# A change to a kernel

A Trainium2 kernel in raw Bass. Each change is traced through the code before it is run; then its result is given, and at the end why.

## The inputs

From the reference program:

~~~python
kernel_name = 'mk_perceiver_d4_seqx_r4_7e44f1'
~~~

The reference program's inputs, by name, type and shape:

~~~text
x: float32 [4, 256, 256]
ctx_1024: float32 [4, 4096, 256]
L0_xattn_Wq: float32 [256, 256]
L0_xattn_Wk: float32 [256, 256]
L0_xattn_Wv: float32 [256, 256]
L0_xattn_Wo: float32 [256, 256]
L0_xattn_q_norm_w: float32 [16]
L0_xattn_k_norm_w: float32 [16]
L0_attn_time_maa_x: float32 [256]
L0_attn_time_maa_w: float32 [256]
L0_attn_time_maa_k: float32 [256]
L0_attn_time_maa_v: float32 [256]
L0_attn_time_maa_r: float32 [256]
L0_attn_time_maa_g: float32 [256]
L0_attn_time_maa_w1: float32 [256, 160]
L0_attn_time_maa_w2: float32 [5, 32, 256]
L0_attn_time_decay: float32 [256]
L0_attn_time_decay_w1: float32 [256, 64]
L0_attn_time_decay_w2: float32 [64, 256]
L0_attn_time_faaaa: float32 [16, 16]
L0_attn_W_r: float32 [256, 256]
L0_attn_W_k: float32 [256, 256]
L0_attn_W_v: float32 [256, 256]
L0_attn_W_g: float32 [256, 256]
L0_attn_W_o: float32 [256, 256]
L0_attn_ln_gamma: float32 [256]
L0_attn_ln_beta: float32 [256]
L0_ffn_gate_w: float32 [64, 256]
L0_ffn_w_gate: float32 [64, 192, 256]
L0_ffn_w_up: float32 [64, 192, 256]
L0_ffn_w_down: float32 [64, 256, 192]
L1_xattn_Wq: float32 [256, 256]
L1_xattn_Wkv: float32 [256, 512]
L1_xattn_Wo: float32 [256, 256]
L1_xattn_rel_bias: float32 [32, 16]
L1_attn_r1_w: float32 [256, 128]
L1_attn_r1_b: float32 [128]
L1_attn_ln_g: float32 [128]
L1_attn_ln_b: float32 [128]
L1_attn_r2_w: float32 [128, 6]
L1_attn_r2_b: float32 [6]
L1_attn_temp: float32 [1]
L1_attn_route_bias: float32 [6]
L1_attn_W1: float32 [6, 256, 384]
L1_attn_b1: float32 [6, 384]
L1_attn_W2: float32 [6, 384, 256]
L1_attn_b2: float32 [6, 256]
L1_ffn_Wg: float32 [16, 256]
L1_ffn_W1: float32 [16, 256, 256]
L1_ffn_b1: float32 [16, 256]
L1_ffn_W2: float32 [16, 256, 256]
L1_ffn_b2: float32 [16, 256]
L1_ffn_W3: float32 [16, 256, 256]
L1_ffn_b3: float32 [16, 256]
L2_xattn_Wq: float32 [256, 256]
L2_xattn_Wk: float32 [256, 256]
L2_xattn_Wv: float32 [256, 256]
L2_xattn_Wo: float32 [256, 256]
L2_attn_W_in: float32 [3072, 256]
L2_attn_b_in: float32 [3072]
L2_attn_W_out: float32 [256, 1024]
L2_attn_b_out: float32 [256]
L2_ffn_ln_g: float32 [256]
L2_ffn_ln_b: float32 [256]
L2_ffn_wq: float32 [256, 256]
L2_ffn_wk: float32 [256, 256]
L2_ffn_wv: float32 [256, 256]
L2_ffn_wo: float32 [256, 256]
L2_ffn_gate_w: float32 [8, 256]
L2_ffn_w1: float32 [8, 256, 1024]
L2_ffn_b1: float32 [8, 1024]
L2_ffn_w2: float32 [8, 1024, 256]
L2_ffn_b2: float32 [8, 256]
L3_xattn_Wq: float32 [256, 256]
L3_xattn_bq: float32 [256]
L3_xattn_Wk: float32 [256, 256]
L3_xattn_bk: float32 [256]
L3_xattn_Wv: float32 [256, 256]
L3_xattn_bv: float32 [256]
L3_xattn_Wp: float32 [256, 256]
L3_xattn_bp: float32 [256]
L3_attn_W_u: float32 [256, 256]
L3_attn_b_u: float32 [256]
L3_attn_W_g: float32 [256, 256]
L3_attn_b_g: float32 [256]
L3_attn_A: float32 [256, 256]
L3_attn_Bm: float32 [256, 256]
L3_attn_Cm: float32 [256, 256]
L3_attn_D: float32 [256]
L3_ffn_W1: float32 [1024, 256]
L3_ffn_b1: float32 [1024]
L3_ffn_W2: float32 [256, 1024]
L3_ffn_b2: float32 [256]
L3_ffn_scale: float32 []
~~~

## The kernel

This version passes the check below. Parts that the changes do not touch are left out, as marked.

~~~python
from contextlib import ExitStack, contextmanager
import math
import concourse.bass as bass
from concourse import mybir
F32 = mybir.dt.float32
BF16 = mybir.dt.bfloat16
ALU = mybir.AluOpType
ACT = mybir.ActivationFunctionType
AX = mybir.AxisListType
P = 128
B, T, C = 4, 256, 256
N = B * T
TT = N // P
CT = C // P
S = 4096
KT = S // P
KC = 512
BANK = 512
H, D = 16, 16
HT = P // D
class Core:
    def __init__(self, nc, ctx, dram):
        self.nc, self.ctx, self.dram = nc, ctx, dram
        sb = lambda name, shape, dt=F32: ctx.enter_context(nc.sbuf_tensor(name, shape, dt))
        self.x = sb("x_tok", [P, TT, C])
        self.xn = sb("xn_tok", [P, TT, C])
        self.xnT = sb("xn_feat", [P, CT, N])
        self.ident = sb("ident", [P, P])
        self.ones = sb("ones", [P, P])
        self.identb = sb("identb", [P, P], BF16)
        self.fold = sb("fold", [P, 32])
# ... lines 32 to 37 stand in the diff
            return ctx.enter_context(self.nc.sbuf_tensor(f"t{self.count}", shape, dt))
        return tensor
@contextmanager
def phase(core, *names):
    nc = core.nc
    core.count += 1
    sems = [nc.alloc_semaphore(f"p{core.count}_{n}") for n in names]
# ... lines 45 to 48 left out
def chain(engine, sem):
    count = [0]
    def link(instruction):
        count[0] += 1
        instruction.then_inc(sem, 1)
        engine.wait_ge(sem, count[0])
    return link
def load(core, pairs):
    with phase(core, "landed") as (block, landed):
        @block.sync
        def _(sp):
            for dst, src in pairs:
                sp.dma_start(dst, src).then_inc(landed, 16)
            sp.wait_ge(landed, 16 * len(pairs))
def ktiles(ap):
    return ap.rearrange("(k p) n -> p k n", p=P)
def layer_norm(core, src, dst, dstT, loads=(), eps=1e-5, gain=None, shift=None, bias=None,
               constants=()):
    nc, ps = core.nc, core.ps
    with ExitStack() as c:
        sb = core.allocator(c)
        stats, mv, rstd = sb([P, TT, 6]), sb([P, TT, 2]), sb([P, TT])
        with phase(core, "landed", "stats_done", "agg", "var_ready", "root_done", "rstd_done", "norm_done",
# ... lines 72 to 74 left out
            def _(sp):
                for d, s in loads:
                    sp.dma_start(d, s).then_inc(landed, 16)
                if loads:
                    sp.wait_ge(landed, 16 * len(loads))
# ... lines 80 to 96 left out
                def _(pool):
                    link = chain(pool, set_done)
                    for d, value in constants:
                        link(nc.gpsimd.memset(d, value))
            if bias is not None:
                @block.gpsimd
                def _(pool):
                    pool.wait_ge(landed, 16 * len(loads))
                    for t in range(TT):
                        pool.wait_ge(norm_done, t + 1)
                        nc.gpsimd.tensor_tensor(src[:, t, :], src[:, t, :], bias, ALU.add)
            @block.tensor
            def _(pe):
                for t in range(TT):
                    pe.wait_ge(norm_done, t + 1)
                    for k in range(CT):
                        nc.tensor.transpose(ps[:, CT * (t // 4) + k, (t % 4) * P:(t % 4 + 1) * P],
                                            dst[:, t, k * P:(k + 1) * P], core.ident[:, :]).then_inc(turned, 1)
# ... lines 115 to 129 left out
def linear_features(core, w, x, kt, mt, finish, engine="scalar", cols=N):
    nc, ps = core.nc, core.ps
# ... lines 132 to 150 left out
def linear_tokens(core, x, w, kt, m, finish, engine="vector", tiles=TT):
    nc, ps = core.nc, core.ps
# ... lines 153 to 170 left out
def add_to_residual(core):
    return lambda t, product: core.nc.vector.tensor_tensor(core.x[:, t, :], product, core.x[:, t, :], ALU.add)
def setup(core):
    nc, d = core.nc, core.dram
    load(core, [(core.ident[:, :], d["c_ident"]), (core.block16[:, :], d["c_block16"]),
                (core.fold[:, :], d["c_fold"]),
                (core.x[:, :, :], d["x"].rearrange("b (t p) c -> p (b t) c", p=P))])
    with phase(core) as (block,):
        @block.vector
        def _(dve):
            nc.vector.memset(core.ones[:, :], 1.0)
            nc.vector.tensor_copy(core.identb[:, :], core.ident[:, :])
def store(core, out):
    nc = core.nc
    with phase(core, "stored") as (block, stored):
        @block.sync
        def _(sp):
            sp.dma_start(out.rearrange("b (t p) c -> p (b t) c", p=P), core.x[:, :, :]).then_inc(stored, 16)
            sp.wait_ge(stored, 16)
def l3_ffn(core):
    nc, d, ps = core.nc, core.dram, core.ps
    HID = 1024
    MT = HID // P
    with ExitStack() as c:
        sb = core.allocator(c)
# ... lines 196 to 210 left out
        layer_norm(core, core.x, core.xn, core.xnT, loads=[
            (w1[:, :, :], ktiles(d["L3_ffn_W1"])), (w2[:, :, :], ktiles(d["L3_ffn_W2"])),
            (b1[:, :], d["L3_ffn_b1"]), (b2[:, :], d["L3_ffn_b2"]),
            (scale[:, :], d["L3_ffn_scale"]),
            (rowmask[:, :, 0], d["c_eye4"]), (blockmask[:, :], d["c_block4"])], bias=b2[:, :])
        tok = lambda b, first: xnd[b, first:first + 8, :].rearrange("(i two) c -> i two c", two=2)[:, 0, :]
        with phase(core, "out_tok", "in_tok", "w") as (block, out_tok, in_tok, w):
            @block.sync
            def _(sp):
                sp.dma_start(xnd.rearrange("b (t p) c -> p (b t) c", p=P), core.xn[:, :, :]).then_inc(out_tok, 16)
# ... lines 221 to 245 left out
            def _(pe):
                for b in range(B):
                    for k in range(CT):
                        mm = nc.tensor.matmul(ps[0:4, b, 0:T], od1[:, b, k, :], core.xnT[:, k, b * T:(b + 1) * T],
                                              start=k == 0, stop=k == CT - 1)
                mm.then_inc(ready, 1)
            @block.scalar
            def _(act):
                act.wait_ge(ready, 1)
                nc.scalar.copy(p1[:, :].rearrange("p (b t) -> p b t", b=B), ps[0:4, 0:4, 0:T])
# ... lines 256 to 269 left out
            def _(act):
                for i, (m, b) in enumerate(tiles):
                    act.wait_ge(product_ready, i + 1)
                    nc.scalar.activation(h[:, m, b * T:(b + 1) * T], ps[:, i % 8, 0:T], ACT.Gelu,
                                         bias=b1[:, m:m + 1]).then_inc(bank_free, 1)
# ... lines 275 to 284 left out
            def _(act):
                act.wait_ge(ready, 1)
                nc.scalar.copy(g[:, :].rearrange("p (b t) -> p b t", b=B), ps[0:16, 0:4, 0:T])
# ... lines 288 to 297 left out
            def _(dve):
                for t in range(TT):
                    dve.wait_ge(product_ready, t + 1)
                    nc.vector.tensor_tensor(core.x[:, t, :], ps[:, t, 0:C], core.x[:, t, :], ALU.add)
def l3_attn(core):
    nc, d, ps = core.nc, core.dram, core.ps
    LEVELS = int(math.log2(T))
    with ExitStack() as c:
        sb = core.allocator(c)
# ... lines 307 to 311 left out
        layer_norm(core, core.x, core.xn, core.xnT, loads=[
            (wu[:, :, :], ktiles(d["L3_attn_W_u"])), (wg[:, :, :], ktiles(d["L3_attn_W_g"])),
            (wb[:, :, :], ktiles(d["L3_attn_Bm"])), (wc[:, :, :], ktiles(d["L3_attn_Cm"])),
            (bu[:, :], d["L3_attn_b_u"]), (bg[:, :], d["L3_attn_b_g"]), (dd[:, :], d["L3_attn_D"]),
            (power[0][:, 0, :, :], ktiles(d["L3_attn_A"])), (power[0][:, 1, :, :], ktiles(d["L3_attn_AT"]))], bias=dd[:, :])
# ... lines 317 to 323 left out
            def _(dve):
                for k in range(CT):
                    nc.vector.tensor_tensor(u[:, k, :], u[:, k, :], gate[:, k, :], ALU.mult)
# ... lines 327 to 370 left out
def l3_xattn(core):
    nc, d, ps = core.nc, core.dram, core.ps
    CH = KC // P
    with ExitStack() as c:
        sb = core.allocator(c)
# ... lines 376 to 387 left out
        layer_norm(core, core.x, core.xn, core.xnT, loads=[
            (wq[:, :, :], ktiles(d["L3_xattn_Wq"])), (wp[:, :, :], ktiles(d["L3_xattn_Wp"])),
            (wkv[:, :, :], ktiles(d["L3_xattn_Wkv"])),
            (bq[:, :], d["L3_xattn_bq"]), (bp[:, :], d["L3_xattn_bp"]), (bkv[:, :], d["L3_xattn_bkv"])],
            bias=bp[:, :])
# ... lines 393 to 433 left out
        pairs = [(ch, i) for ch in range(S // KC) for i in range(CH // 2)]
        with phase(core) as (block,):
            @block.gpsimd
            def _(pool):
                nc.gpsimd.memset(v[:, :, :, :, P:P + 1], 1.0)
        with nc.Fori(0, B) as b:
            names = ["landed_even", "landed_odd", "product_ready", "k_biased", "max_done", "centred", "exp_done",
                     "sum_done", "inverted", "k_ready", "v_ready", "kv_done"]
            with phase(core, *names) as (block, landed_even, landed_odd, product_ready, k_biased, max_done, centred,
                                         exp_done, sum_done, inverted, k_ready, v_ready, kv_done):
                landed = (landed_even, landed_odd)
# ... lines 445 to 515 left out
                def _(pool):
                    for j in range(len(pairs)):
                        pool.wait_ge(max_done, j + 1)
                        nc.gpsimd.tensor_tensor(h2(ek[:, j % 4]), h2(ek[:, j % 4]), spread2(ksmall[:, 0, j % 2]),
                                                ALU.subtract).then_inc(centred, 1)
# ... lines 521 to 558 left out
def l0_attn(core):
    nc, d, ps = core.nc, core.dram, core.ps
    FIVE, TM, TD = 5, 32, 64
    EPS = 1e-5 * 8 ** 2
    with ExitStack() as c:
        sb = core.allocator(c)
# ... lines 565 to 568 left out
        with ExitStack() as c2:
# ... lines 570 to 577 left out
            layer_norm(core, core.x, core.xn, core.xnT, loads=[
# ... lines 579 to 581 left out
                (decay[:, :], d["L0_attn_decay"]), (u[:, :], d["L0_attn_u"]),
                (gamma[:, :], d["L0_attn_gamma"]), (beta[:, :], d["L0_attn_beta"]),
                (sel[:, :, :], d["c_sel"]), (wo[:, :, :], ktiles(d["L0_attn_W_o"]))]
                + [(proj[:, i, :, :], ktiles(d["L0_attn_W_" + n])) for i, n in enumerate("rkvg")])
            seq = lambda tile, f: tile[:, f, :].rearrange("p (b t) -> p b t", b=B)
            with phase(core, "w") as (block, w):
                @block.vector
                def _(dve):
                    link = chain(dve, w)
                    for f in range(CT):
                        x = seq(core.xnT, f)
                        nc.vector.tensor_tensor(seq(xx, f)[:, :, 1:], x[:, :, 0:T - 1], x[:, :, 1:], ALU.subtract)
                        link(nc.vector.tensor_scalar(seq(xx, f)[:, :, 0:1], x[:, :, 0:1], -1.0, None, ALU.mult))
                        nc.vector.scalar_tensor_tensor(out=mixed[:, f, :], in0=xx[:, f, :], scalar=maa[:, 0, f:f + 1],
                                                       in1=core.xnT[:, f, :], op0=ALU.mult, op1=ALU.add)
# ... lines 597 to 607 left out
                def _(act):
                    for part, width in ((0, P), (1, TM)):
                        for n in range(2):
                            act.wait_ge(ready, 2 * part + n + 1)
                            nc.scalar.activation(m[0:width, part, n * BANK:(n + 1) * BANK],
                                                 ps[0:width, 2 * part + n, :], ACT.Tanh)
            def mix(i):
                base, part = (TM * i, 0) if i < 4 else (0, 1)
                with phase(core, "ready", "w") as (block, ready, w):
                    @block.tensor
                    def _(pe):
                        for f in range(CT):
                            for n in range(2):
                                nc.tensor.matmul(ps[:, 2 * f + n, :], w2[base:base + TM, part, f * P:(f + 1) * P],
                                                 m[base:base + TM, part, n * BANK:(n + 1) * BANK],
                                                 start=True, stop=True, tile_position=(base, 0)).then_inc(ready, 1)
# ... lines 624 to 672 left out
            def _(dve):
                for f in range(CT):
                    nc.vector.scalar_tensor_tensor(out=bonus[:, f, :], in0=r[:, f, :], scalar=u[:, f:f + 1],
                                                   in1=k[:, f, :], op0=ALU.mult, op1=ALU.mult)
                nc.vector.memset(scan[:, :, :, 0:1], 0.0)
        linear_block(core, core.block16, bonus, lambda f, n, q: nc.vector.tensor_tensor(
            at(y, f, n), q, at(v, f, n), ALU.mult), "vector")
        units = [(f, n, i) for f in range(CT) for n in range(2) for i in range(D)]
# ... lines 681 to 711 left out
            def _(pool):
                for j, (f, n, i) in enumerate(units):
                    pool.wait_ge(bank_free, j + 1)
                    if j >= 1:
                        pool.wait_ge(summed, j)
                    nc.gpsimd.tensor_tensor(at(y, f, n), at(y, f, n), prod[:, j % 3, :], ALU.add).then_inc(summed, 1)
# ... lines 718 to 721 left out
            def _(dve):
                for f in range(CT):
                    nc.vector.tensor_tensor(y[:, f, :], t1[:, f, :], t1[:, f, :], ALU.mult)
# ... lines 725 to 728 left out
            def _(act):
                for f in range(CT):
                    nc.scalar.activation(bonus[:, f, :], bonus[:, f, :], ACT.Sqrt).then_inc(root, 1)
# ... lines 732 to 743 left out
    nc, ps = core.nc, core.ps
# ... lines 745 to 747 left out
        def _(pe):
            for i, (f, n) in enumerate(tiles):
                nc.tensor.matmul(ps[:, i, :], w[:, :], x[:, f, n * BANK:(n + 1) * BANK], start=True,
                                 stop=True).then_inc(ready, 1)
# ... lines 752 to 759 left out
def pick_top(core, dve, link, scores, left, top, few):
    nc = core.nc
    for t in range(TT):
        last = nc.vector.max(top[:, t, :], scores[:, t, :])
# ... lines 764 to 766 left out
    for t in range(TT):
        last = nc.vector.match_replace(left[:, t, :], top[:, t, :], scores[:, t, :], -2.0)
    link(last)
def expert_bias(core, weights, bias, e):
    nc, ps = core.nc, core.ps
    with ExitStack() as c:
        wT = core.allocator(c)([e, N])
        with phase(core, "turned", "copied", "ready") as (block, turned, copied, ready):
# ... lines 775 to 784 left out
            def _(act):
                for half in range(2):
                    act.wait_ge(turned, 4 * half + 4)
                    nc.scalar.copy(wT[:, half * BANK:(half + 1) * BANK], ps[0:e, half, :]).then_inc(copied, 1)
            @block.vector
            def _(dve):
                for t in range(TT):
                    dve.wait_ge(ready, t // 2 * 2 + 2)
                    nc.vector.tensor_tensor(core.x[:, t, :], ps[:, 2 + t // 2, (t % 2) * C:(t % 2 + 1) * C],
                                            core.x[:, t, :], ALU.add)
def l0_ffn(core):
    nc, d, ps = core.nc, core.dram, core.ps
    E, F, PICK = 64, 192, 8
    with ExitStack() as c:
        sb = core.allocator(c)
        gate = sb([P, CT, E])
        s, left, weights = sb([P, TT, E]), sb([P, TT, E]), sb([P, TT, E])
        top, small = sb([P, TT, 8]), sb([P, 3, TT, 1])
        layer_norm(core, core.x, core.xn, core.xnT, loads=[(gate[:, :, :], ktiles(d["L0_ffn_gate_w"]))])
        linear_tokens(core, core.xnT, gate, CT, E, lambda t, q: nc.vector.tensor_copy(s[:, t, :], q))
        spread = lambda i: small[:, i].to_broadcast([P, TT, E])
        with phase(core, "centred", "exp_done", "w") as (block, centred, exp_done, w):
            @block.vector
            def _(dve):
                link = chain(dve, w)
                link(nc.vector.tensor_reduce(small[:, 0, :, 0], s[:, :, :], AX.X, ALU.max))
                nc.vector.tensor_tensor(s[:, :, :], s[:, :, :], spread(0), ALU.subtract).then_inc(centred, 1)
# ... lines 812 to 819 left out
                link(nc.vector.tensor_scalar(left[:, :, :], left[:, :, :], -1.0, None, ALU.is_le))
                link(nc.vector.tensor_tensor(weights[:, :, :], s[:, :, :], left[:, :, :], ALU.mult))
                nc.vector.tensor_tensor(weights[:, :, :], weights[:, :, :], spread(2), ALU.mult)
            @block.scalar
# ... lines 824 to 950 stand in the diff
    FT = F // P
    with ExitStack() as c:
        sb = core.allocator(c)
        r1w, r2w = sb([P, CT, HR]), sb([HR, E])
        rows = sb([P, HR])
# ... lines 956 to 958 left out
        hr, hn, hT = sb([P, TT, HR]), sb([P, TT, HR]), sb([P, N])
        s, left, weights = sb([P, TT, PAD]), sb([P, TT, PAD]), sb([P, TT, E])
        top, small = sb([P, TT, 8]), sb([P, 3, TT, 1])
# ... lines 962 to 965 left out
        layer_norm(core, core.x, core.xn, core.xnT, loads=[
            (r1w[:, :, :], ktiles(d["L1_attn_r1_w"])), (r2w[:, :], d["L1_attn_r2_w"]), (rows[:, :], d["L1_attn_r1_b"]),
            (lng[:, :], d["L1_attn_ln_g"]), (lnb[:, :], d["L1_attn_ln_b"]), (r2b[:, :], d["L1_attn_r2_b"]),
            (route_bias[:, :], d["L1_attn_route_bias"]), (temp[:, :], d["L1_attn_temp"]),
            (b1[:, :, :], d["L1_attn_b1"]), (b2[:, :], d["L1_attn_b2"]),
            (w1[0][:, :, :], ktiles(d["L1_attn_W1"][0])), (w2[0][:, :, :], ktiles(d["L1_attn_W2"][0]))])
        linear_tokens(core, core.xnT, r1w, CT, HR, lambda t, q: nc.vector.tensor_tensor(
            hr[:, t, :], q, rows[:, :], ALU.add))
        with phase(core, "w", "var_ready", "root_done", "norm_done", "turned", "gelu_done", "logits", "exp_done",
# ... lines 975 to 977 left out
            def _(dve):
# ... lines 979 to 987 left out
                for t in range(TT):
                    nc.vector.tensor_scalar(hn[:, t, :], hr[:, t, :], mv[:, t, 0:1], rstd[:, t:t + 1],
                                            ALU.subtract, ALU.mult).then_inc(norm_done, 1)
# ... lines 991 to 1029 left out
        with nc.Fori(0, E // 2) as q:
            with phase(core, "w_b", "refilled", "up_ready", "h_ready", "down_ready", "down_used") as (
                    block, w_b, refilled, up_ready, h_ready, down_ready, down_used):
                units = [(e, m, n) for e in range(2) for m in range(FT) for n in range(2)]
# ... lines 1034 to 1081 left out
def l1_ffn(core):
    nc, d, ps = core.nc, core.dram, core.ps
    E, G, I, PICK, PICKG, ROUTE = 16, 4, 256, 4, 2, 2.5
    IT, GP = I // P, 16
    with ExitStack() as c:
        sb = core.allocator(c)
        gate = sb([P, CT, E])
        s, masked, left, weights = (sb([P, TT, E]) for _ in range(4))
        gs, gleft = sb([P, TT, GP]), sb([P, TT, GP])
        top, small = sb([P, TT, 8]), sb([P, TT, 1])
# ... lines 1092 to 1094 left out
        gate_h, h = sb([P, 2, BANK]), sb([P, 2, IT, N])
        layer_norm(core, core.x, core.xn, core.xnT, loads=[
            (gate[:, :, :], ktiles(d["L1_ffn_Wg"])), (b1[:, :, :], d["L1_ffn_b1"]), (b3[:, :, :], d["L1_ffn_b3"]),
            (b2[:, :], d["L1_ffn_b2"]),
            (w13[0][:, :, :, :], d["L1_ffn_W13"][0]), (w2[0][:, :, :], ktiles(d["L1_ffn_W2"][0]))])
# ... lines 1100 to 1187 left out
    nc, ps = core.nc, core.ps
    total = sum(w for _, w in spans)
    with ExitStack() as c:
        sb = core.allocator(c)
# ... lines 1192 to 1264 left out
def l2_attn(core):
    nc, d, ps = core.nc, core.dram, core.ps
    HD = 64
    M = H * HD // P
    with ExitStack() as c:
        sb = core.allocator(c)
        w_in, w_out = sb([P, CT, 3 * H * HD]), sb([P, M, C])
        b_qk, b_v, b_out = sb([P, 2 * M]), sb([P, H * HD]), sb([P, C])
        cos, sin, turn = sb([P, T]), sb([P, T]), sb([P, P])
# ... lines 1274 to 1277 left out
        layer_norm(core, core.x, core.xn, core.xnT, loads=[
            (w_in[:, :, :], ktiles(d["L2_attn_W_in"])), (w_out[:, :, :], ktiles(d["L2_attn_W_out"])),
            (b_qk[:, :], d["L2_attn_b_qk"]), (b_v[:, :], d["L2_attn_b_v"]), (b_out[:, :], d["L2_attn_b_out"]),
            (cos[:, :], d["c_cos64"]), (sin[:, :], d["c_sin64"]), (turn[:, :], d["c_turn64"]),
            (causal_wide[:, :], d["c_causal"])])
        with phase(core, "w") as (block, w):
            @block.vector
            def _(dve):
                nc.vector.tensor_copy(identb[:, :], core.ident[:, :])
                nc.vector.tensor_copy(causal[:, :], causal_wide[:, :])
                nc.vector.tensor_scalar(b_qk[:, 0:M], b_qk[:, 0:M], HD ** -0.5, None, ALU.mult)
                for t in range(TT):
                    nc.vector.tensor_tensor(core.x[:, t, :], core.x[:, t, :], b_out[:, :], ALU.add)
# ... lines 1291 to 1361 left out
                def _(pe):
                    for t in range(2):
                        for m in range(M):
                            mm = nc.tensor.matmul(ps[:, t, 0:C], o[:, m, t * P:(t + 1) * P], w_out[:, m, :],
                                                  start=m == 0, stop=m == M - 1)
                        mm.then_inc(ready, 1)
                @block.vector
                def _(dve):
                    for t in range(2):
                        dve.wait_ge(ready, t + 1)
                        x = core.x[:, bass.ds(2 * b + t, 1), :]
                        nc.vector.tensor_tensor(x, ps[:, t:t + 1, 0:C], x, ALU.add)
def l2_ffn(core):
    nc, d, ps = core.nc, core.dram, core.ps
    NH, HD, E, FD, TPE = 32, 8, 8, 1024, 64
    FT = FD // P
    with ExitStack() as c:
        sb = core.allocator(c)
# ... lines 1380 to 1393 left out
                def _(pool):
                    nc.gpsimd.memset(vz[:, :, :, :], 0.0)
# ... lines 1396 to 1520 left out
def project_first(core, wq, queries, q_rope, scale, wk, wv, context, keys, v, k_rope):
    nc, ps = core.nc, core.ps
    rope = q_rope is not None
    with ExitStack() as c_:
        sb = core.allocator(c_)
# ... lines 1526 to 1533 left out
        with phase(core, *names) as (block, ctx_a, ctx_b, tab_a, tab_b, product, high_done, rest_done, middle_done,
# ... lines 1535 to 1537 left out
            QC, C_ALL = N // KC, N // KC + S // KC
# ... lines 1539 to 1700 left out
        self.core, self.w, self.w_v, self.v, self.source, self.dest = core, w, w_v, v, source, dest
# ... lines 1702 to 1710 left out
        self.ctx_in, self.tab_in, self.stored = (ctx_a, ctx_b), (tab_a, tab_b), (stored_a, stored_b)
        self.chunks, self.units = S // KC, CT * S // KC
# ... lines 1713 to 1727 left out
        for slot in range(2):
# ... lines 1729 to 1732 left out
        mm = self.core.nc.tensor.matmul(self.out, self.w[:, k, f * P:(f + 1) * P], self.ctx[:, c % 2, k, :],
                                        start=k == 0, stop=k == CT - 1)
# ... lines 1735 to 1822 left out
    for part, (first, count) in enumerate(K_RUNS):
        src = keys[part, h * D:(h + 1) * D, :].unsqueeze(0).to_broadcast([count, D, S])
# ... lines 1825 to 1828 left out
def attend_context(core, keys, v, qstack, kstack, bias, att, coming=None):
    nc, ps = core.nc, core.ps
# ... lines 1831 to 1845 left out
        sb = core.allocator(c)
# ... lines 1847 to 2084 left out
                def _(pool):
                    for u in range(new.units):
                        if rope:
                            new.rotate(pool, u)
                        new.low_parts(pool, u)
def output_product(core, att, attT, wo, b, moved=None, first=None):
    nc, ps = core.nc, core.ps
# ... lines 2092 to 2096 left out
            def _(sp):
                queries, keys, qstack, kstack = first
                sp.dma_start(qstack[0:SHIFT], queries).then_inc(landed, 16)
                load_keys(sp, keys, kstack, 0, landed)
                sp.wait_ge(landed, 16 * (1 + KEY_DMAS))
# ... lines 2102 to 2115 left out
        def _(act):
            act.wait_ge(turned, 1)
            nc.scalar.copy(attT[:, :, :], ps[:, 0:CT, 0:T]).then_inc(copied, 1)
            if moved:
                nc.scalar.copy(moved[1][:, CUT:CUT2], moved[0][:, CUT:CUT2])
        if moved:
            @block.gpsimd
            def _(pool):
                nc.gpsimd.tensor_copy(moved[1][:, CUT2:], moved[0][:, CUT2:])
# ... lines 2125 to 2132 left out
def attend_by_key(core, keys, v, qstack, kstack, att, coming=None):
    nc, ps = core.nc, core.ps
# ... lines 2135 to 2138 left out
        sb = core.allocator(c)
# ... lines 2140 to 2289 left out
                def _(pool):
                    for u in range(new.units):
                        new.low_parts(pool, u)
def context_attention(core, prefix, by_key=False, scale=1.0, rope=False, bias=False):
    nc, d = core.nc, core.dram
    queries, keys = d["scratch_q"], d["scratch_k"]
    with ExitStack() as c:
        sb = core.allocator(c)
# ... lines 2298 to 2305 left out
        if rope:
            qw, kw, turn, eps = sb([P, 1]), sb([P, 1]), sb([P, P]), sb([P, 1])
# ... lines 2308 to 2329 left out
            def _(sp):
                sp.dma_start(qstack[0:SHIFT], of_batch(0)[0]).then_inc(landed, 16)
                load_keys(sp, keys[0], k97, 0, landed)
                sp.wait_ge(landed, 16 * (1 + KEY_DMAS))
# ... lines 2334 to 2336 left out
def distance_bias(core, prefix, by_key, by_query):
    nc, d, ps = core.nc, core.dram, core.ps
    W = 4 * P
    HB = BANK // P
    with ExitStack() as c:
        sb = core.allocator(c)
        table, onehot, rows, mirror = sb([32, H]), sb([32, W]), sb([H, W]), sb([P, P])
# ... lines 2344 to 2367 left out
            def _(act):
                act.wait_ge(ready, 1)
                nc.scalar.copy(rows[:, :], ps[0:H, 0, :]).then_inc(copied, 1)
                for n, (i, g) in enumerate(banks):
                    act.wait_ge(key_ready, n + 1)
                    nc.scalar.copy(by_key[:, i, g * HB:(g + 1) * HB, :], ps[:, 4 + n % 4, :]).then_inc(key_copied, 1)
# ... lines 2374 to 2384 left out
            def _(dve):
                for n, (i, g) in enumerate(banks):
                    dve.wait_ge(query_ready, n + 1)
                    nc.vector.tensor_copy(by_query[:, i, g * HB:(g + 1) * HB, :],
                                          ps[:, n % 4, :]).then_inc(query_copied, 1)
# ... lines 2390 to 2395 left out
def lay_out(i):
    import numpy as np
    cont = np.ascontiguousarray
    T_ = lambda a: cont(np.swapaxes(a, -1, -2))
    col = lambda a: cont(a.reshape(-1, P).T)
    spread = lambda a: cont(np.broadcast_to(a.reshape(1, -1), (P, a.size)))
    again = lambda a: np.concatenate([a, a[:1]], 0)
# ... lines 2403 to 2415 left out
    o["L0_attn_maa"] = cont(np.stack([col(i["L0_attn_time_maa_" + n]) for n in "xwkvrg"], 1))
    o["L0_attn_w1"] = i["L0_attn_time_maa_w1"]
    o["L0_attn_w2"] = i["L0_attn_time_maa_w2"].reshape(-1, C)
    o["L0_attn_wd1"], o["L0_attn_wd2"] = i["L0_attn_time_decay_w1"], i["L0_attn_time_decay_w2"]
    o["L0_attn_decay"], o["L0_attn_u"] = col(i["L0_attn_time_decay"]), col(i["L0_attn_time_faaaa"])
    o["L0_attn_gamma"], o["L0_attn_beta"] = col(i["L0_attn_ln_gamma"]), col(i["L0_attn_ln_beta"])
# ... lines 2422 to 2433 stand in the diff
    o["L1_attn_r1_b"] = spread(i["L1_attn_r1_b"])
    o["L1_attn_ln_g"], o["L1_attn_ln_b"] = col(i["L1_attn_ln_g"]), col(i["L1_attn_ln_b"])
    for n in ("r2_b", "route_bias", "temp"):
        a = i["L1_attn_" + n].reshape(1, -1)
        o["L1_attn_" + n] = cont(np.broadcast_to(a, (P, a.shape[1])))
    expert_col = lambda a: cont(a.reshape(a.shape[0], -1, P).transpose(2, 0, 1))
# ... lines 2440 to 2477 left out
    half = np.arange(D // 2) * 2
    for n, theta, length in (("q", 32.0, T), ("k", 1000.0, S)):
        freqs = np.float32(theta) ** (-half.astype(np.float32) / np.float32(D))
        ang = freqs[:, None] * np.arange(length, dtype=np.float32)[None, :]
        table = np.stack([np.tile(f(ang), (2 * HT, 1)) for f in (np.cos, np.sin)], 1).astype(np.float32)
# ... lines 2483 to 2496 left out
def perceiver(nc, dram, out, stages=STAGES):
    with ExitStack() as ctx:
        core = Core(nc, ctx, dram)
# ... lines 2500 to 2503 left out
def declare(nc, arrays):
    dram = {k: nc.dram_tensor("in_" + k, v.shape, mybir.dt.from_np(v.dtype), kind="ExternalInput").ap()
            for k, v in arrays.items()}
    dram["scratch_tok"] = nc.dram_tensor("scratch_tok", (B, T, C), F32, kind="Internal").ap()
# ... lines 2508 to 2514 stand in the diff
    import numpy as np
    from concourse import bacc
# ... lines 2517 to 2519 left out
    dram, out = declare(nc, arrays)
# ... lines 2521 to 2523 left out
~~~

## The check

Each version is built for the chip and then run in the instruction-level simulator with its race detector on. The run must end, and the outputs must be finite and agree with the reference within bounds. A version can fail by a data race, a semaphore race, a deadlock, NaN or inf, wrong values, a read of memory that it has not written, or a refusal by the build. The simulator fills memory that was never written with NaN and refuses most reads of bytes that still belong to an earlier tile. The race detector takes semaphore waits and drains, with what follows from them, as order. Queue order serves between TensorE's matmuls and transposes, except in the row-tile case below; on another engine it does not order a compute instruction's write after an earlier compute instruction's read, whatever the distance. It also counts as data races, when nothing orders them, two engines on one PSUM bank and 32-partition quadrant, reads included; two matmuls from different row tiles of one tiling mode into one bank and quadrant; and two Pool instructions in which different Q7 cores both read or both write the same 16 partitions, the cores being counted from each operand's start partition. A wait on an engine's compute instruction covers its earlier compute instructions. Most reads of SBUF or PSUM bytes last written under another tensor's name are refused, padding included.

## Change 1, to the kernel above

~~~diff
--- before.py
+++ after.py
@@ -32,6 +32,7 @@
         self.block16 = sb("block16", [P, P])
         self.ps = ctx.enter_context(nc.psum_tensor("banks", [P, 8, BANK], F32))
         self.count = 0
+        self.cleared = None
     def allocator(self, ctx):
         def tensor(shape, dt=F32):
             self.count += 1
@@ -824,127 +825,222 @@
             def _(act):
                 act.wait_ge(centred, 1)
                 nc.scalar.activation(s[:, :, :], s[:, :, :], ACT.Exp).then_inc(exp_done, 1)
-        sparse_experts(core, weights, E)
-def sparse_experts(core, weights, E):
+        routed_experts(core, s, left, weights, E)
+def routed_experts(core, scores, mask, weights, E):
     nc, d, ps = core.nc, core.dram, core.ps
-    HT3 = 3
-    AHEAD = 2
-    ORDER = (2, 0, 1)
+    F, PICK = 192, 8
+    FH = F // 2
+    TILES = N * PICK // P + E - 1
+    MAGIC = 12582912.0
+    XS, WS, YS, GS = 4, 4, 3, 8
+    placed_rows, made_rows = d["scratch_placed"], d["scratch_made"]
     with ExitStack() as c:
         sb = core.allocator(c)
-        wgu = [sb([P, CT, 2, HT3 * P]) for _ in range(AHEAD)]
-        wd = [sb([P, HT3, C]) for _ in range(AHEAD)]
-        shares = [sb([P, N]) for _ in range(AHEAD)]
-        gs = sb([P, 3, BANK])
-        h = sb([P, AHEAD, HT3, N])
-        wT = sb([E, N])
-        def share_loads(pair, slot):
-            return [(shares[slot][64 * i:64 * i + 64, :],
-                     d["scratch_w"][bass.ds(2 * pair + i, 1), :].to_broadcast([64, N])) for i in range(2)]
-        with phase(core, "turned", "copied", "stored", "landed") as (block, turned, copied, stored, landed):
+        below, column, expert = sb([P, P]), sb([P, 1]), sb([P, 1])
+        table = sb([1, P], mybir.dt.int32)
+        total, run, place = sb([P, TT, E]), sb([P, TT, E]), sb([P, TT, E])
+        ones, count, last, base, over = (sb([P, E]) for _ in range(5))
+        top, share = sb([P, TT, PICK]), sb([P, PICK, TT])
+        slot = sb([P, TT, PICK], mybir.dt.uint32)
+        same = sb([P, 2, TT, E])
+        w = [sb([P, CT * 2 * F + 2 * C]) for _ in range(WS)]
+        rows, rowsT = sb([P, XS, C]), sb([P, 2, CT, P])
+        gate_h, h, hT = sb([P, 2, F]), sb([P, 2, F]), sb([FH, 2, 2, P])
+        y, got = sb([P, YS, C]), sb([P, GS, C])
+        with phase(core, "landed", "counted", "w", "expert_done", "expert_row") as (
+                block, landed, counted, w_, expert_done, expert_row):
+            @block.sync
+            def _(sp):
+                sp.dma_start(below[:, :], d["c_below"]).then_inc(landed, 16)
+                sp.dma_start(column[:, :], d["c_column"]).then_inc(landed, 16)
             @block.tensor
             def _(pe):
+                pe.wait_ge(landed, 32)
+                nc.tensor.matmul(ps[:, 0, :], core.ones[:, :], mask[:, :, :], start=True, stop=True).then_inc(counted, 1)
+                nc.tensor.matmul(ps[:, 1, :], below[:, :], mask[:, :, :], start=True, stop=True).then_inc(counted, 1)
+                pe.wait_ge(expert_done, 1)
+                nc.tensor.matmul(ps[0:1, 2, 0:P], expert[:, :], core.ident[:, :], start=True,
+                                 stop=True).then_inc(expert_row, 1)
+            @block.vector
+            def _(dve):
+                link = chain(dve, w_)
+                nc.vector.memset(ones[:, :], 1.0)
+                link(nc.vector.memset(run[:, 0, :], 0.0))
+                dve.wait_ge(counted, 2)
+                for t in range(1, TT):
+                    link(nc.vector.tensor_tensor(run[:, t, :], ps[:, 0, (t - 1) * E:t * E], run[:, t - 1, :], ALU.add))
+                link(nc.vector.tensor_tensor(count[:, :], ps[:, 0, (TT - 1) * E:TT * E], run[:, TT - 1, :], ALU.add))
+                link(nc.vector.tensor_scalar(count[:, :], count[:, :], 1.0 / P, (P - 1) / P - 0.5 + 0.5 / P, ALU.mult,
+                                             ALU.add))
+                link(nc.vector.tensor_scalar(count[:, :], count[:, :], MAGIC, None, ALU.add))
+                link(nc.vector.tensor_scalar(count[:, :], count[:, :], MAGIC, None, ALU.subtract))
+                link(nc.vector.tensor_tensor_scan(last[:, :], ones[:, :], count[:, :], 0.0, ALU.mult, ALU.add))
+                link(nc.vector.tensor_scalar(over[:, :], last[:, :], column[:, 0:1], None, ALU.is_le))
+                link(nc.vector.tensor_reduce(expert[:, :], over[:, :], AX.X, ALU.add))
+                link(nc.vector.tensor_scalar(expert[:, :], expert[:, :], float(E - 1), None, ALU.min))
+                nc.vector.tensor_copy(base[:, 0:1], expert[:, :]).then_inc(expert_done, 1)
+                link(nc.vector.tensor_tensor(base[:, :], last[:, :], count[:, :], ALU.subtract))
+                link(nc.vector.tensor_scalar(base[:, :], base[:, :], float(P), 1.0, ALU.mult, ALU.add))
+                link(nc.vector.tensor_tensor(place[:, :, :], ps[:, 1, :].rearrange("p (t e) -> p t e", e=E), run[:, :, :],
+                                             ALU.add))
+                link(nc.vector.tensor_tensor(place[:, :, :], place[:, :, :],
+                                             base[:, :].unsqueeze(1).to_broadcast([P, TT, E]), ALU.add))
+                link(nc.vector.tensor_tensor(place[:, :, :], place[:, :, :], mask[:, :, :], ALU.mult))
                 for t in range(TT):
-                    nc.tensor.transpose(ps[0:E, t // 4, (t % 4) * P:(t % 4 + 1) * P], weights[:, t, :],
-                                        core.ident[:, :]).then_inc(turned, 1)
+                    made = nc.vector.max(top[:, t, :], place[:, t, :])
+                link(made)
+                nc.vector.tensor_scalar(slot[:, :, :], top[:, :, :], -1.0, None, ALU.add)
+                dve.wait_ge(expert_row, 1)
+                nc.vector.tensor_copy(table[:, :], ps[0:1, 2, 0:P])
+        names = ["placed", "rows_a", "rows_b", "rows_c", "rows_d", "w_a", "w_b", "w_c", "w_d", "turned", "rows_copied",
+                 "up_ready", "silu_done", "h_ready", "h_turned", "h_copied", "down_ready", "y_ready", "kept_a", "kept_b",
+                 "kept_c", "share_done", "got_a", "got_b", "added"]
+        with phase(core, *names) as (
+                block, placed, rows_a, rows_b, rows_c, rows_d, w_a, w_b, w_c, w_d, turned, rows_copied, up_ready,
+                silu_done, h_ready, h_turned, h_copied, down_ready, y_ready, kept_a, kept_b, kept_c, share_done, got_a,
+                got_b, added):
+            rows_in, w_in, kept = (rows_a, rows_b, rows_c, rows_d), (w_a, w_b, w_c, w_d), (kept_a, kept_b, kept_c)
+            got_in = (got_a, got_b)
+            pairs = [(t, k) for t in range(TT) for k in range(PICK)]
+            up_w = lambda i, k: w[i % WS][:, k * 2 * F:(k + 1) * 2 * F]
+            down_w = lambda i, f: w[i % WS][0:FH, CT * 2 * F + f * C:CT * 2 * F + (f + 1) * C]
+            @block.sync
+            def _(sp):
+                for i in range(TILES):
+                    e = sp.value_load(table[0:1, i:i + 1], min_val=0, max_val=E - 1)
+                    if i >= WS:
+                        sp.wait_ge(down_ready, i - WS + 1)
+                    sp.dma_start(w[i % WS][:, :], d["L0_ffn_w"][bass.ds(e, 1)].rearrange("o p n -> (o p) n")
+                                 ).then_inc(w_in[i % WS], 16)
+            @block.gpsimd
+            def _(pool):
+                if core.cleared is not None:
+                    pool.wait_ge(core.cleared, 16)
+                for t, k in pairs:
+                    nc.gpsimd.indirect_dma_start(
+                        out=placed_rows, out_offset=bass.IndirectOffsetOnAxis(ap=slot[:, t, k:k + 1], axis=0),
+                        in_=core.xn[:, t, :], in_offset=None).then_inc(placed, 16)
+                pool.wait_ge(placed, 16 * len(pairs))
+                def fetch(i):
+                    if i >= XS:
+                        pool.wait_ge(turned, i - XS + 1)
+                    nc.gpsimd.dma_start(rows[:, i % XS, :], placed_rows[i * P:(i + 1) * P, :]).then_inc(rows_in[i % XS], 16)
+                for i in range(XS - 1):
+                    fetch(i)
+                for i in range(TILES):
+                    if i + XS - 1 < TILES:
+                        fetch(i + XS - 1)
+                    pool.wait_ge(y_ready, i + 1)
+                    nc.gpsimd.dma_start(made_rows[i * P:(i + 1) * P, :], y[:, i % YS, :]).then_inc(kept[i % YS], 16)
+                for s in range(YS):
+                    pool.wait_ge(kept[s], 16 * len(range(s, TILES, YS)))
+                for j, (t, k) in enumerate(pairs):
+                    if j >= GS:
+                        pool.wait_ge(added, j - GS + 1)
+                    nc.gpsimd.indirect_dma_start(
+                        out=got[:, j % GS, :], out_offset=None, in_=made_rows,
+                        in_offset=bass.IndirectOffsetOnAxis(ap=slot[:, t, k:k + 1], axis=0)).then_inc(got_in[j % 2], 16)
+            @block.tensor
+            def _(pe):
+                def turn(i):
+                    pe.wait_ge(rows_in[i % XS], 16 * (i // XS + 1))
+                    if i >= 2:
+                        pe.wait_ge(rows_copied, i - 1)
+                    for k in range(CT):
+                        mm = nc.tensor.transpose(ps[:, i % 2, k * P:(k + 1) * P], rows[:, i % XS, k * P:(k + 1) * P],
+                                                 core.ident[:, :])
+                    mm.then_inc(turned, 1)
+                def up(i):
+                    pe.wait_ge(w_in[i % WS], 16 * (i // WS + 1))
+                    pe.wait_ge(rows_copied, i + 1)
+                    if i >= 2:
+                        pe.wait_ge(h_ready, i - 1)
+                    for k in range(CT):
+                        mm = nc.tensor.matmul(ps[:, 2 + i % 2, 0:2 * F], rowsT[:, i % 2, k, :], up_w(i, k), start=k == 0,
+                                              stop=k == CT - 1)
+                    mm.then_inc(up_ready, 1)
+                def turn_h(i):
+                    pe.wait_ge(h_ready, i + 1)
+                    if i >= 2:
+                        pe.wait_ge(h_copied, i - 1)
+                    for f in range(2):
+                        mm = nc.tensor.transpose(ps[0:FH, 4 + i % 2, f * P:(f + 1) * P], h[:, i % 2, f * FH:(f + 1) * FH],
+                                                 core.ident[:, :])
+                    mm.then_inc(h_turned, 1)
+                def down(i):
+                    pe.wait_ge(h_copied, i + 1)
+                    if i >= 2:
+                        pe.wait_ge(y_ready, i - 1)
+                    for f in range(2):
+                        mm = nc.tensor.matmul(ps[:, 6 + i % 2, 0:C], hT[:, i % 2, f, :], down_w(i, f), start=f == 0,
+                                              stop=f == 1)
+                    mm.then_inc(down_ready, 1)
+                turn(0)
+                for i in range(TILES + 2):
+                    if i + 1 < TILES:
+                        turn(i + 1)
+                    if 0 <= i - 2 < TILES:
+                        down(i - 2)
+                    if i < TILES:
+                        up(i)
+                    if 0 <= i - 1 < TILES:
+                        turn_h(i - 1)
             @block.scalar
             def _(act):
-                for half in range(2):
-                    act.wait_ge(turned, 4 * half + 4)
-                    nc.scalar.copy(wT[:, half * BANK:(half + 1) * BANK], ps[0:E, half, :]).then_inc(copied, 1)
-            @block.sync
-            def _(sp):
-                sp.dma_start(wgu[0][:, :, :, :], d["L0_ffn_wgu"][0]).then_inc(landed, 16)
-                sp.dma_start(wd[0][:, :, :], d["L0_ffn_wd"][0]).then_inc(landed, 16)
-                sp.wait_ge(copied, 2)
-                sp.dma_start(d["scratch_w"][0:E], wT[:, :]).then_inc(stored, 16)
-                sp.dma_start(d["scratch_w"][E:E + 2], wT[0:2, :]).then_inc(stored, 16)
-                sp.wait_ge(stored, 32)
-                for dst, src in share_loads(0, 0):
-                    sp.dma_start(dst, src).then_inc(landed, 16)
-                sp.wait_ge(landed, 64)
-        UPS = 2 * HT3
-        DOWNS = 3 * TT
-        with nc.Fori(0, E // (2 * AHEAD)) as q:
-            with phase(core, "wgu_b", "wd_b", "shares_b", "refilled", "up_ready", "silu_done", "shared", "h_ready",
-                       "down_ready", "down_used") as (block, wgu_b, wd_b, shares_b, refilled, up_ready, silu_done,
-                                                      shared, h_ready, down_ready, down_used):
-                units = [(e, j, n) for e in range(AHEAD) for j in ORDER for n in range(2)]
-                downs = [(e, j, t) for e in range(AHEAD) for j in ORDER for t in range(TT)]
-                @block.sync
-                def _(sp):
-                    sp.dma_start(wgu[1][:, :, :, :], d["L0_ffn_wgu"][AHEAD * q + 1]).then_inc(wgu_b, 16)
-                    for dst, src in share_loads(AHEAD * q + 1, 1):
-                        sp.dma_start(dst, src).then_inc(shares_b, 16)
-                    sp.dma_start(wd[1][:, :, :], d["L0_ffn_wd"][AHEAD * q + 1]).then_inc(wd_b, 16)
-                    sp.wait_ge(up_ready, 2 * UPS)
-                    sp.dma_start(wgu[0][:, :, :, :], d["L0_ffn_wgu"][AHEAD * q + 2]).then_inc(refilled, 16)
-                    sp.wait_ge(shared, 2)
-                    for dst, src in share_loads(AHEAD * q + 2, 0):
-                        sp.dma_start(dst, src).then_inc(refilled, 16)
-                    sp.wait_ge(down_ready, DOWNS)
-                    sp.dma_start(wd[0][:, :, :], d["L0_ffn_wd"][AHEAD * q + 2]).then_inc(refilled, 16)
-                    sp.wait_ge(refilled, 64)
-                @block.tensor
-                def _(pe):
-                    for i, (e, j, n) in enumerate(units):
-                        if i == UPS:
-                            pe.wait_ge(wgu_b, 16)
+                def copy_rows(i):
+                    act.wait_ge(turned, i + 1)
+                    if i >= 2:
+                        act.wait_ge(up_ready, i - 1)
+                    nc.scalar.copy(rowsT[:, i % 2, :, :], ps[:, i % 2, 0:C].rearrange("p (k t) -> p k t", k=CT)
+                                   ).then_inc(rows_copied, 1)
+                copy_rows(0)
+                for i in range(TILES + 2):
+                    if i + 1 < TILES:
+                        copy_rows(i + 1)
+                    if 0 <= i - 2 < TILES:
+                        j = i - 2
+                        act.wait_ge(down_ready, j + 1)
+                        if j >= YS:
+                            act.wait_ge(kept[j % YS], 16 * (j // YS))
+                        nc.scalar.copy(y[:, j % YS, :], ps[:, 6 + j % 2, 0:C]).then_inc(y_ready, 1)
+                    if i < TILES:
+                        act.wait_ge(up_ready, i + 1)
                         if i >= 2:
-                            pe.wait_ge(h_ready, i - 1)
-                        for kind in range(2):
-                            for k in range(CT):
-                                mm = nc.tensor.matmul(ps[:, 2 * (i % 2) + kind, :],
-                                                      wgu[e][:, k, kind, j * P:(j + 1) * P],
-                                                      core.xnT[:, k, n * BANK:(n + 1) * BANK],
-                                                      start=k == 0, stop=k == CT - 1)
-                            mm.then_inc(up_ready, 1)
-                    for i, (e, j, t) in enumerate(downs):
-                        if i == 0:
-                            pe.wait_ge(h_ready, UPS)
-                        if i == DOWNS:
-                            pe.wait_ge(h_ready, 2 * UPS)
-                            pe.wait_ge(wd_b, 16)
-                        if i >= 4:
-                            pe.wait_ge(down_used, i - 3)
-                        nc.tensor.matmul(ps[:, 4 + i % 4, 0:C], h[:, e, j, t * P:(t + 1) * P], wd[e][:, j, :],
-                                         start=True, stop=True).then_inc(down_ready, 1)
-                @block.scalar
-                def _(act):
-                    for i, (e, j, n) in enumerate(units):
-                        act.wait_ge(up_ready, 2 * i + 1)
-                        if i >= 3:
-                            act.wait_ge(h_ready, i - 2)
-                        nc.scalar.activation(gs[:, i % 3, :], ps[:, 2 * (i % 2), :], ACT.Silu).then_inc(silu_done, 1)
-                @block.gpsimd
-                def _(pool):
-                    for i, (e, j, n) in enumerate(units):
-                        if j == 2:
-                            if e == 1 and n == 0:
-                                pool.wait_ge(shares_b, 32)
-                            pool.wait_ge(silu_done, i + 1)
-                            nc.gpsimd.tensor_tensor(gs[:, i % 3, :], gs[:, i % 3, :],
-                                                    shares[e][:, n * BANK:(n + 1) * BANK], ALU.mult).then_inc(shared, 1)
-                @block.vector
-                def _(dve):
-                    for i, (e, j, n) in enumerate(units):
+                            act.wait_ge(h_ready, i - 1)
+                        nc.scalar.activation(gate_h[:, i % 2, :], ps[:, 2 + i % 2, 0:F], ACT.Silu).then_inc(silu_done, 1)
+            @block.vector
+            def _(dve):
+                for k in range(PICK):
+                    if k >= 1:
+                        dve.wait_ge(share_done, 3 * k)
+                    nc.vector.tensor_tensor(same[:, 0, :, :], place[:, :, :], top[:, :, k:k + 1].to_broadcast([P, TT, E]),
+                                            ALU.is_equal).then_inc(share_done, 1)
+                    dve.wait_ge(share_done, 3 * k + 1)
+                    nc.vector.tensor_tensor(same[:, 1, :, :], same[:, 0, :, :], weights[:, :, :],
+                                            ALU.mult).then_inc(share_done, 1)
+                    dve.wait_ge(share_done, 3 * k + 2)
+                    nc.vector.tensor_reduce(share[:, k, :], same[:, 1, :, :], AX.X, ALU.add).then_inc(share_done, 1)
+                for i in range(TILES + 1):
+                    if i < TILES:
                         dve.wait_ge(silu_done, i + 1)
-                        dve.wait_ge(up_ready, 2 * i + 2)
-                        if j == 2:
-                            dve.wait_ge(shared, 2 * e + n + 1)
-                        nc.vector.tensor_tensor(h[:, e, j, n * BANK:(n + 1) * BANK], gs[:, i % 3, :],
-                                                ps[:, 2 * (i % 2) + 1, :], ALU.mult).then_inc(h_ready, 1)
-                    for i, (e, j, t) in enumerate(downs):
-                        dve.wait_ge(down_ready, i + 1)
-                        if i >= TT:
-                            dve.wait_ge(down_used, i - TT + 1)
-                        product, x = ps[:, 4 + i % 4, 0:C], core.x[:, t, :]
-                        if j == 2:
-                            nc.vector.tensor_tensor(x, product, x, ALU.add).then_inc(down_used, 1)
-                        else:
-                            nc.vector.scalar_tensor_tensor(out=x, in0=product,
-                                                           scalar=weights[:, t, bass.ds(2 * AHEAD * q + 2 * e + j, 1)],
-                                                           in1=x, op0=ALU.mult, op1=ALU.add).then_inc(down_used, 1)
+                        if i >= 2:
+                            dve.wait_ge(h_turned, i - 1)
+                        nc.vector.tensor_tensor(h[:, i % 2, :], ps[:, 2 + i % 2, F:2 * F], gate_h[:, i % 2, :],
+                                                ALU.mult).then_inc(h_ready, 1)
+                    if i >= 1:
+                        j = i - 1
+                        dve.wait_ge(h_turned, j + 1)
+                        if j >= 2:
+                            dve.wait_ge(down_ready, j - 1)
+                        nc.vector.tensor_copy(hT[:, j % 2, :, :], ps[0:FH, 4 + j % 2, 0:C].rearrange(
+                            "p (f t) -> p f t", f=2)).then_inc(h_copied, 1)
+                dve.wait_ge(share_done, 3 * PICK)
+                for j, (t, k) in enumerate(pairs):
+                    dve.wait_ge(got_in[j % 2], 16 * (j // 2 + 1))
+                    if k >= 1:
+                        dve.wait_ge(added, j)
+                    nc.vector.scalar_tensor_tensor(out=core.x[:, t, :], in0=got[:, j % GS, :], scalar=share[:, k, t:t + 1],
+                                                   in1=core.x[:, t, :], op0=ALU.mult, op1=ALU.add).then_inc(added, 1)
 def l1_attn(core):
     nc, d, ps = core.nc, core.dram, core.ps
     E, F, HR, PICK, PAD = 6, 384, 128, 2, 16
@@ -2422,12 +2518,13 @@
     for n in "rkvgo":
         o["L0_attn_W_" + n] = i["L0_attn_W_" + n]
     o["L0_ffn_gate_w"] = T_(i["L0_ffn_gate_w"])
-    def paired(w):
-        w = w.reshape(32, 2, 192, -1)
-        return np.concatenate([w[:, :, 0:P].reshape(32, 2 * P, -1), w[:, :, P:].reshape(32, P, -1)], 1)
-    gu = np.stack([paired(i["L0_ffn_w_gate"]), paired(i["L0_ffn_w_up"])], 1)
-    o["L0_ffn_wgu"] = again(gu.reshape(32, 2, 3 * P, CT, P).transpose(0, 4, 3, 1, 2))
-    o["L0_ffn_wd"] = again(paired(T_(i["L0_ffn_w_down"])).reshape(32, 3, P, C).transpose(0, 2, 1, 3))
+    gu = np.concatenate([i["L0_ffn_w_gate"], i["L0_ffn_w_up"]], 1)
+    gu = gu.transpose(0, 2, 1).reshape(64, CT, P, 2 * 192).transpose(0, 2, 1, 3).reshape(64, P, -1)
+    down = T_(i["L0_ffn_w_down"]).reshape(64, 2, 96, C).transpose(0, 2, 1, 3).reshape(64, 96, 2 * C)
+    down = np.concatenate([down, np.zeros((64, 32, 2 * C), np.float32)], 1)
+    o["L0_ffn_w"] = np.concatenate([gu, down], 2)
+    o["c_below"] = np.triu(np.ones((P, P), np.float32), 1)
+    o["c_column"] = np.arange(P, dtype=np.float32).reshape(P, 1)
     for n in ("r1_w", "r2_w", "b2"):
         o["L1_attn_" + n] = i["L1_attn_" + n]
     o["L1_attn_W1"], o["L1_attn_W2"] = again(i["L1_attn_W1"]), again(i["L1_attn_W2"])
@@ -2508,7 +2605,8 @@
     dram["scratch_bias"] = nc.dram_tensor("scratch_bias", (H, 4 * P), F32, kind="Internal").ap()
     dram["scratch_q"] = nc.dram_tensor("scratch_q", (6, D, H, N), BF16, kind="Internal").ap()
     dram["scratch_k"] = nc.dram_tensor("scratch_k", (B, 3, C, S), BF16, kind="Internal").ap()
-    dram["scratch_w"] = nc.dram_tensor("scratch_w", (66, N), F32, kind="Internal").ap()
+    dram["scratch_placed"] = nc.dram_tensor("scratch_placed", (P * P, C), F32, kind="Internal").ap()
+    dram["scratch_made"] = nc.dram_tensor("scratch_made", (P * P, C), F32, kind="Internal").ap()
     out = nc.dram_tensor("out", (B, T, C), F32, kind="ExternalOutput").ap()
     return dram, out
 def kernel(**inputs):
~~~

### Trace

1. Diff by hunk.
- `Core`: adds `self.cleared = None`.
- `l0_ffn`: calls `routed_experts(core, s, left, weights, E)` in place of `sparse_experts`.
- Phase one: matmuls into banks 0, 1 and 2; vector work on `run`, `count`, `last`, `base`, `place`, `top`, `slot`, `table`; semaphores `landed`, `counted`, `w_`, `expert_done`, `expert_row`.
- Phase two: 64 scatters into `scratch_placed`, 127 expert tiles over banks 0 to 7, stores to `scratch_made`, 64 gathers into `got`, adds into `core.x`.
- `lay_out`: packs `L0_ffn_w`, adds `c_below` and `c_column`.
- `declare`: drops `scratch_w`, adds `scratch_placed` and `scratch_made`, each (16384, 256).

2. Routing arithmetic. `below` is `np.triu(..., 1)`, so the matmul gives, for token p, the picks among tokens q < p of its tile. `run` adds the totals of earlier tiles. For `count`, 0 gives 0.496, rounding to 0; 1 gives 0.504, to 1; 128 gives 1.496, to 1; 129 gives 1.504, to 2. The MAGIC pair is thus a ceiling. `last` is the inclusive scan, and `base` becomes 128 times the exclusive scan, plus 1. Eight positive places per token exist, `max` finds eight, and `slot` subtracts 1. Slots are unique and below 127 * 128 = 16256. The values hold.

3. Weight packing. Each expert row is CT * 384 + 512 = 1280 floats, the width of `w[...]`. `down` fills 96 rows and zeroes 32; `down_w` reads rows 0 to 95. `table` is clamped to 63, so the last tiles load a legal expert.

4. First-phase order. `counted` reaches 2 before the vector engine reads banks 0 and 1, and `expert_row` precedes the read of bank 2. One pair stands out: `nc.vector.tensor_copy(base[:, 0:1], expert[:, :]).then_inc(expert_done, 1)` is followed by `link(nc.vector.tensor_tensor(base[:, :], last[:, :], count[:, :], ALU.subtract))`. Is the second write to `base` ordered after the first? No vector wait on `expert_done` stands between. Both are writes by one in-order engine, and the first value of `base` is read by nobody. The check states the write-after-read case and leaves this case less plain, so it remains a possible race.

5. Tile pipeline, by hand. At i=0 the PE runs `turn(0)`, `turn(1)`, `up(0)`. At i=1 it runs `turn(2)`, needing `rows_copied` 1 from `copy_rows(0)`; then `up(1)` and `turn_h(0)`. At i=2, `down(0)` needs `h_copied` 1, which the vector engine gives after `turn_h(0)`. At a middle trip i=60, `down(58)` needs `y_ready` 57, given by ScalarE at its trip 58. `up(60)` needs weights 60, issued after `down_ready` 57, from `down(56)` at trip 58. The last trip, i=128, runs `down(126)`. No cycle appears.

6. Bank sharing. `turn` uses 0/1, gated by `rows_copied`; `up` uses 2/3, gated by `h_ready` i-1, whose vector read itself follows `silu_done`; `turn_h` uses 4/5, gated by `h_copied`; `down` uses 6/7, gated by `y_ready`. ScalarE and VectorE never share a bank unordered, since the vector read of 2 + i % 2 waits for `silu_done`. These close.

7. Slots. `rowsT` waits `up_ready` i-1, `gate_h` waits `h_ready` i-1, `h` waits `h_turned` i-1, `hT` waits `down_ready` j-1, and `y` slot j % 3 waits `kept` at 16 * (j // 3). `rows` slot i % 4 waits `turned` i-3. Each of these DMA semaphores has one transfer in flight.

8. Who writes each row of `scratch_placed` before it is fetched? The scatters write 64 * 128 = 8192 rows. The fetch loop reads `placed_rows[i * P:(i + 1) * P, :]` for i from 0 to 126, or 16256 rows. At least 8064 rows read were not scattered: the padding of each expert's last tile, and whole tiles past the last used one. The only hint of a clear is `if core.cleared is not None: pool.wait_ge(core.cleared, 16)`. `self.cleared = None` is new, and no line of the diff assigns a semaphore to it or stores zeros into `scratch_placed`. The tensor's name is itself new, so no unchanged line can write it. The padding rows are therefore never written.

9. What do those rows do? The simulator's fill puts NaN in them. The DMA that fills `rows` reads that NaN. Token rows stay apart in the two matmuls, so with a pass-through transpose the gathers, which read only valid slots, could avoid them. If the transpose multiplies by the identity, NaN spreads to every token of that tile. Either way the fetch reads NaN. It is certain on every schedule, since tile 126 is fetched whatever the routing.

10. Gathers. `got_in[j % 2]` counts DMAs 0, 2, 4 and 6, which are all issued before any `added` wait, since `GS` is 8. The vector engine waits `got_in[0] >= 16` for j=0. The Trainium skill's DMA page says two DMAs in flight on one semaphore can fill the count with each other's early engine completions. So the wait for gather 0 can be met partly by gather 2's increments, and `got[:, 0, :]` may not have fully landed. That is a real semaphore fault, but it lies after the whole tile loop.

11. Scatters. 64 indirect writes go to distinct rows under `placed`, with one wait for 1024. The count is total, so it closes. The adds into `core.x` wait `added` j for k >= 1, and k=0 touches a new t.

12. Weighing. Three findings: the unordered double write of `base` (earliest, but uncertain as a reported race), the never-written rows of `scratch_placed` (certain, in the tile loop), and the shared gather semaphores (last). The forecast is that the run meets NaN from the uncleared padding rows, with a race report on `base` or `got_in` as the main alternatives.

Verdict before the run: it produces NaN or inf (chance of passing: 8 in 100).

### Result

The version failed with a data race.

~~~text
RaceCondition: Single-core race (core 0)
WRITE(t128) without proper synchronization with prior op WRITE(t128) which is DVE instruction #2195, but this WRITE is only synchronized with DVE instructions through #2194.
Prior Instruction I-11413 : DVE TensorCopy wait:S[p145_w]>=16 out=[dt.float32@t128_set:[[64, 128], [1, 1]]] in=[dt.float32@t120_set:[[1, 128], [1, 1]]]  update:S[p145_expert_done]++1
Current Instruction I-11414 : DVE TensorTensor out=[dt.float32@t128_set:[[64, 128], [1, 64]]] in=[dt.float32@t127_set:[[64, 128], [1, 64]], dt.float32@t126_set:[[64, 128], [1, 64]]] op=AluOpType.subtract  update:S[p145_w]++1
~~~

## Trying a fix

Step 4 found it: t128 is `base`. I-11413, DVE #2195, copies `expert` (t120) into it; I-11414 overwrites it, synchronized only through #2194. The copy serves only as a signal, so the linked minimum should raise `expert_done` itself. Steps 8 and 10 hold too and are mended.

~~~diff
--- before.py
+++ after.py
@@ -833,5 +833,5 @@
     TILES = N * PICK // P + E - 1
     MAGIC = 12582912.0
-    XS, WS, YS, GS = 4, 4, 3, 8
+    XS, WS, YS, GS = 4, 4, 3, 2
     placed_rows, made_rows = d["scratch_placed"], d["scratch_made"]
     with ExitStack() as c:
@@ -854,4 +854,9 @@
                 sp.dma_start(below[:, :], d["c_below"]).then_inc(landed, 16)
                 sp.dma_start(column[:, :], d["c_column"]).then_inc(landed, 16)
+                sp.wait_ge(landed, 32)
+                sp.wait_ge(w_, 1)
+                for n in range(P // XS):
+                    sp.dma_start(ktiles(placed_rows[n * XS * P:(n + 1) * XS * P, :]), rows[:, :, :]).then_inc(landed, 16)
+                sp.wait_ge(landed, 32 + 16 * (P // XS))
             @block.tensor
             def _(pe):
@@ -866,4 +871,5 @@
                 link = chain(dve, w_)
                 nc.vector.memset(ones[:, :], 1.0)
+                nc.vector.memset(rows[:, :, :], 0.0)
                 link(nc.vector.memset(run[:, 0, :], 0.0))
                 dve.wait_ge(counted, 2)
@@ -878,6 +884,5 @@
                 link(nc.vector.tensor_scalar(over[:, :], last[:, :], column[:, 0:1], None, ALU.is_le))
                 link(nc.vector.tensor_reduce(expert[:, :], over[:, :], AX.X, ALU.add))
-                link(nc.vector.tensor_scalar(expert[:, :], expert[:, :], float(E - 1), None, ALU.min))
-                nc.vector.tensor_copy(base[:, 0:1], expert[:, :]).then_inc(expert_done, 1)
+                nc.vector.tensor_scalar(expert[:, :], expert[:, :], float(E - 1), None, ALU.min).then_inc(expert_done, 1)
                 link(nc.vector.tensor_tensor(base[:, :], last[:, :], count[:, :], ALU.subtract))
                 link(nc.vector.tensor_scalar(base[:, :], base[:, :], float(P), 1.0, ALU.mult, ALU.add))
~~~

Only one write of `base` stays before its linked update, and PE waits for the minimum. Zeros cover all 16384 placed rows before the scatters; `landed` ends at 544, its late increments following the counted 32. With `GS` at 2 each gather semaphore has one transfer in flight. Risks left are the unordered scatters, if judged by whole tensor, and the 127 register loads. A pass is somewhat likelier than not. Chance of passing: 62 in 100.

The patched version passed the check.

The run confirms the whole patch in the simulator; it was not run on a chip. It cures the fault, since the overlapping write is gone. The first write of `base` is now the linked subtraction, and its in-place update follows that link's wait. The clearing and `GS` hunks were not tested alone, so neither is proven needed. `GS` at 2 gives up gathers in flight, two instead of eight, and the guard on `core.cleared` stays dead code.

## Why change 1 failed

The deciding rule comes from the check's text: waits and drains count as order, and among compute instructions queue order serves only between TensorE's matmuls and transposes, except in the row-tile case. Before the change none of these lines existed. Elsewhere in the chain the wait that `link` places after each instruction passed to it protects the next one, and the copy stood outside it.

Harm on a chip is unclear. The Trainium skill's PSUM page calls VectorE's queue strict FIFO, and its VectorE page warns that the DRAIN is no data-visibility fence; what it measures is a stale read after a write, not two writes. A late first write would spoil column 0 of `base`.

The trace in hindsight. Step 4 quoted the right pair and saw that VectorE never waits on `expert_done`. It then leaned on "both are writes by one in-order engine" and on the value having no reader, and left the case "less plain". VectorE queue order is not in the check's list of what counts as order, so the race was certain on every schedule. Step 12 repeated "uncertain" and ranked the pair below the NaN, although this phase runs before any row is fetched.

Steps 8 and 9 describe rows that are fetched though nothing wrote them, at least 8064 of 16256. No run shows how that would have been reported; the patched version lacks it, since it zeroes `scratch_placed` before the scatters. Step 10's shared gather semaphores are supported by the skill's warning about two DMAs in flight on one semaphore. The patched version keeps both semaphores, but has only one gather in flight on each. That failure was not run either. The counts in steps 2, 5 and 7 hold.

To carry over. When an instruction inserted into a semaphore chain signals a different semaphore from its neighbours, check whether any later instruction on that engine, before a wait or drain that covers the inserted one, touches the same bytes, with at least one of the two writing. For this check, two overlapping VectorE writes that no wait or drain orders are a race even if nobody reads the first value.
